# A change to a kernel

A Trainium2 kernel in raw Bass. Each change is traced through the code before it is run; then its result is given, and at the end why.

## The inputs

The reference program's inputs, by name, type and shape:

~~~text
L0_attn_x: float32 [1, 2048, 128]
L0_attn_time_decay: float32 [128, 1]
L0_attn_time_first: float32 [128, 1]
L0_attn_time_mix: float32 [1, 1, 128]
L0_attn_Wk: float32 [128, 128]
L0_attn_Wv: float32 [128, 128]
L0_attn_Wr: float32 [128, 128]
L0_attn_Wo: float32 [128, 128]
L0_ffn_Wg: float32 [128, 8]
L0_ffn_bg: float32 [8]
L0_ffn_W1: float32 [8, 128, 512]
L0_ffn_b1: float32 [8, 512]
L0_ffn_W2: float32 [8, 512, 128]
L0_ffn_b2: float32 [8, 128]
L0_ffn_Ws1: float32 [1, 128, 512]
L0_ffn_bs1: float32 [1, 512]
L0_ffn_Ws2: float32 [1, 512, 128]
L0_ffn_bs2: float32 [1, 128]
L0_c: float32 [1, 128]
L0_wmod: float32 [128, 768]
L1_attn_Wq: float32 [128, 128]
L1_attn_bq: float32 [128]
L1_attn_Wk: float32 [128, 128]
L1_attn_bk: float32 [128]
L1_attn_Wv: float32 [128, 128]
L1_attn_bv: float32 [128]
L1_ffn_router_w: float32 [8, 128]
L1_ffn_wg: float32 [8, 128, 512]
L1_ffn_wu: float32 [8, 128, 512]
L1_ffn_wd: float32 [8, 512, 128]
L1_c: float32 [1, 128]
L1_wmod: float32 [128, 768]
~~~

## The kernel

This version passes the check below. Parts that the changes do not touch are left out, as marked.

~~~python
from contextlib import ExitStack, contextmanager
import concourse.bass as bass
from concourse import mybir
F32 = mybir.dt.float32
BF16 = mybir.dt.bfloat16
I32 = mybir.dt.int32
ALU = mybir.AluOpType
ACT = mybir.ActivationFunctionType
AX = mybir.AxisListType
D = 128
NT = 2048
TB = 512
NB = NT // TB
NTILE = NT // 128
E = 8
F = 512
FC = F // 128
H = 16
DK = D // H
# ... lines 20 to 29 left out
NCAND = 2 ** ROUND_BITS - 1
# ... lines 31 to 33 left out
XW = 256
XT = 2 * NT // XW + E - 1
XB = 4
XG = 6
NCHUNK = 2 * XT
WX = F + FC * D + FC + D
TD, TF, TM, C0, C1, BQ, BK = range(7)
SA, CA, GA, SB, CB, GB = range(6)
class Shared:
# ... lines 43 to 52 stand in the diff
        last = dve.bn_aggr(S.moments[:, 4 * b + u, :], S.stats[:, 4 * b + u, :])
    last.then_inc(S.ln_moments, 1)
# ... lines 55 to 61 left out
def rows_normal(eng, S, k, b):
    eng.wait_ge(S.ln_root, NB * k + b + 1)
    for u in range(4):
        t = 4 * b + u
        last = eng.tensor_scalar(S.hn[:, t, :], S.x_tok[:, t, :], S.moments[:, t, 0:1], S.inv_sd[:, t:t + 1], ALU.subtract, ALU.mult)
    last.then_inc(S.hn_ready, 1)
def rows_turn(pe, S, k, b, bank):
    n = NB * k + b + 1
    pe.wait_ge(S.hn_ready, n)
    if n > 2:
        pe.wait_ge(S.h_ready, n - 2)
    for u in range(4):
        last = pe.transpose(bank[:, blk(u, 128)], S.hn[:, 4 * b + u, :], S.ident)
    last.then_inc(S.hn_turned, 1)
# ... lines 76 to 80 left out
    def link(ins):
        S.linked += 1
        ins.then_inc(S.link_sem, 1)
        eng.wait_ge(S.link_sem, S.linked)
    return link
def router_block(pe, S, logits_ps, router_w, k, b, done):
    pe.wait_ge(S.h_ready, NB * k + b + 1)
    for u in range(4):
        t = 4 * b + u
        last = pe.matmul(logits_ps[:, blk(t, E)], h_tile(S, k, t), router_w, start=True, stop=True)
    last.then_inc(done, 1)
def stage_mix(nc, S, A):
    with ExitStack() as ctx:
        sb = lambda n, s, d=F32: ctx.enter_context(nc.sbuf_tensor(n, s, d))
        ps = lambda n: ctx.enter_context(nc.psum_tensor(n, [128, TB], F32))
# ... lines 96 to 98 left out
        w_out = sb("w_out", [128, D])
        small = sb("small", [128, 16])
# ... lines 101 to 115 stand in the diff
        logits_ps, mod_ps = ps("logits0"), ps("mod_ps")
        decay, first, one_m_tm = small[:, 0:1], small[:, 1:2], small[:, 2:3]
        silu_c, c_exp = small[:, 4:6], small[:, 6:8]
        mods = S.mod[:, :].rearrange("p (l m) -> p l m", l=2)
        sem = S.sem
        w_in, wmix_in, c_exped, silu_done, mod_mm = sem("w_in"), sem("wmix_in"), sem("c_exped"), sem("silu_done"), sem("mod_mm")
# ... lines 122 to 128 stand in the diff
        def _(pool):
# ... lines 130 to 132 left out
            def bound_k(b):
                pool.wait_ge(k_copied, b + 1)
# ... lines 135 to 159 stand in the diff
            sp.dma_start(S.cols[:, :], A["cols"]).then_inc(S.cols_in, 16)
            sp.dma_start(S.x_tok[:, blk(0, 4), :], A["x_rows"][:, blk(0, 4), :]).then_inc(S.x_in[0], 16)
            sp.dma_start(wmod[:, 0, 0:2 * D], A["wmod"][:, 0, 0:2 * D]).then_inc(w_in, 16)
            sp.dma_start(S.consts[:, 0:128], A["consts"][:, 0:128]).then_inc(S.ident_in, 16)
            for b in range(1, NB):
                sp.dma_start(S.x_tok[:, blk(b, 4), :], A["x_rows"][:, blk(b, 4), :]).then_inc(S.x_in[b], 16)
# ... lines 166 to 168 left out
            sp.dma_start(S.wr0[:, :], A["wg0"]).then_inc(S.rest_in, 16)
# ... lines 170 to 175 stand in the diff
                             S.hn[:, blk(b, 4), :]).then_inc(S.h_stored, 16)
        @block.tensor
        def _(pe):
# ... lines 179 to 188 left out
            def kvr(b):
                pe.wait_ge(S.h_ready, b + 1)
                for j, bank in enumerate((k_ps, v_ps, r_ps)):
                    if b:
                        pe.wait_ge((k_copied, kv_done, r_read)[j], b)
# ... lines 194 to 204 stand in the diff
            pe.wait_ge(S.rest_in, 64)
# ... lines 206 to 212 left out
            for n, j in enumerate((GA, GB, 6 + GB)):
                last = pe.matmul(mod_ps[:, 128 + 128 * n:256 + 128 * n], S.mod[:, j:j + 1].to_broadcast([128, 128]), S.ident,
                                 start=True, stop=True)
# ... lines 216 to 229 stand in the diff
            act.activation(c_exp, S.cols[:, C0:C1 + 1], ACT.Exp, scale=-1.0).then_inc(c_exped, 1)
            act.activation(first, S.cols[:, TF:TF + 1], ACT.Exp).then_inc(coef, 1)
            act.activation(decay, S.cols[:, TD:TD + 1], ACT.Exp).then_inc(coef, 1)
            act.wait_ge(coef, 2)
            act.activation(decay, decay, ACT.Exp, scale=-1.0).then_inc(coef, 1)
            act.wait_ge(S.one_set, 1)
# ... lines 236 to 266 stand in the diff
            dve.memset(sum_kv[:, 0:1], 0.0)
            dve.memset(sum_k[:, 0:1], 0.0)
            link(dve.memset(decay_row[:, :], 0.0))
# ... lines 270 to 276 left out
            def stats(b):
# ... lines 278 to 308 left out
            def out_weights():
# ... lines 310 to 356 stand in the diff
def top2_vector(dve, S, link, R, layer):
    wide = lambda a: a.unsqueeze(2).to_broadcast([128, NTILE, E])
    rev = S.rev.unsqueeze(1).to_broadcast([128, NTILE, E])
# ... lines 360 to 365 left out
    def pick(src, top, hot):
# ... lines 367 to 383 left out
        self.top1 = sb(f"rt{k}_top1", [128, NTILE])
        self.top2 = sb(f"rt{k}_top2", [128, NTILE])
def stage_gelu_moe(nc, S, A):
    with ExitStack() as ctx:
# ... lines 388 to 395 stand in the diff
        hit = sb("hit0", [128, 128])
        rank = sb("rank0", [128, 128])
        count = sb("count0", [128, 1])
# ... lines 399 to 405 left out
        slot_part = sb("slot_part0", [128, 2, NTILE], I32)
        slot_chunk = sb("slot_chunk0", [128, 2, NTILE], I32)
        part_f = sb("part_f0", [128, 2, NTILE])
        chunk_f = sb("chunk_f0", [128, 2, NTILE])
        in_chunk = sb("in_chunk0", [128, 2, NTILE, NCHUNK])
        tagged = sb("tagged0", [128, 2, NTILE, 2, NCHUNK])
        row_f = sb("row_f0", [128, 2, NCHUNK])
        gates = sb("gates0", [128, NCHUNK])
        from_row = sb("from_row0", [128, NCHUNK], I32)
# ... lines 415 to 421 stand in the diff
        hid_sb = sb("hid_sb", [128, FC, TB])
        hid = [S.sd[:, blk(f)] for f in range(FC)] + [hid_sb[:, f, :] for f in range(FC)]
        in_part = S.y_tok
# ... lines 425 to 428 left out
        turn_ps, slot_ps = aside[:, 128:256], aside[:, 256:384]
        offset_ps, total_ps, start_ps, passed_ps = aside[:, 384:385], aside[:, 385:386], aside[:, 386:387], aside[:, 388:388 + XT + XB]
        map_ps = aside[:, 416:416 + 2 * NCHUNK]
        part_iota, chunk_iota = maps[:, 0:128], maps[:, 128:128 + NCHUNK]
# ... lines 433 to 469 stand in the diff
            def turn_sel():
                pe.wait_ge(sorted_0, 1)
                pe.transpose(turn_ps, R.gate[:, :, :].rearrange("p e c -> p (e c)"), S.ident).then_inc(turned_0, 1)
# ... lines 473 to 482 left out
            def turn_slots():
                pe.wait_ge(sorted_0, 2)
                pe.wait_ge(w_row_ready, 1)
# ... lines 486 to 492 stand in the diff
                if n == 3:
# ... lines 494 to 600 left out
        def _(dve):
# ... lines 602 to 631 left out
                link(dve.tensor_reduce(slot_f[:, k, :], R.p[:, :, :], AX.X, ALU.add))
# ... lines 633 to 639 stand in the diff
                x = S.x_tok[:, blk(b, 4), :]
                dve.tensor_tensor(x, x, shared_ps[b % 3][:, :].rearrange("p (t d) -> p t d", d=D), ALU.add).then_inc(shared_read, 1)
            wide_c = lambda a, n: a.unsqueeze(2).to_broadcast([128, n, NCHUNK])
            for k, top in enumerate((R.top1, R.top2)):
                link(dve.tensor_tensor(in_chunk[:, k, :, :], wide_c(chunk_f[:, k, :], NTILE),
# ... lines 645 to 654 stand in the diff
            link(dve.scalar_tensor_tensor(row_f[:, 0, :], row_ps, 0.0, spare_row, ALU.is_equal, ALU.mult))
# ... lines 656 to 689 left out
        def _(pool):
# ... lines 691 to 699 left out
            def scatter(t):
                pool.wait_ge(y_scaled, t + 1)
# ... lines 702 to 707 stand in the diff
                gather(t)
            for t in range(XT):
# ... lines 710 to 712 left out
Q_PARTS = (0, 0, 0, 1, 1, 2)
K_PARTS = (0, 1, 2, 0, 1, 0)
KP = DK * len(Q_PARTS)
KM = KP + 3
VW = DK + 1
HEAD_B = 64
def stage_qkv(nc, S, A):
# ... lines 720 to 747 stand in the diff
                    sp.dma_start(A["qk_parts"][j].rearrange("s d h t -> (d h) s t")[:, :, blk(b)],
# ... lines 749 to 755 stand in the diff
                    n = 2 * b + j
                    if n >= 2:
                        pe.wait_ge(rest_done, n - 1)
                    pe.matmul(qk_ps[j][:, :], wqkv[:, j, :], h_block(S, 2, b), start=True, stop=True).then_inc(qk_mm, 1)
# ... lines 760 to 764 left out
            def place(b):
                for j in range(2):
                    pe.wait_ge(part3, 2 * b + j + 1)
                    for p in range(2):
                        n = 4 * b + 2 * j + p
                        if n >= 2:
                            pe.wait_ge(placed, n - 1)
                        for s in range(3):
                            last = pe.matmul(pick_ps[n % 2][0:HEAD_B + KP, :], pick[:, j, p, s, :], parts[:, b % 2, j, s, :],
                                             start=(s == 0), stop=(s == 2))
                        last.then_inc(picked, 1)
# ... lines 776 to 779 left out
# ... lines 780 to 786 stand in the diff
            place(1)
            project(3)
            place(2)
# ... lines 790 to 795 stand in the diff
                act.activation(h_block(S, 2, b), turn_ps[b % 2][:, :], ACT.Identity, bias=S.mod[:, 6 + SA:7 + SA],
                               scale=S.mod[:, 6 + CA:7 + CA]).then_inc(S.h_ready, 1)
            def place(b):
                for j, op in enumerate((S.qop, S.kop)):
                    for p in range(2):
                        n = 4 * b + 2 * j + p
                        act.wait_ge(picked, n + 1)
                        rows = slice(0, HEAD_B + KP)
                        if j == 0:
                            act.activation(op[rows, p, blk(b)], pick_ps[n % 2][rows, :], ACT.Copy).then_inc(placed, 1)
                        else:
                            act.activation(op[rows, p, blk(b)], pick_ps[n % 2][rows, :], ACT.Identity,
                                           bias=one_col[rows, :]).then_inc(placed, 1)
# ... lines 809 to 834 left out
            place(NB - 1)
        @block.vector
# ... lines 837 to 843 stand in the diff
                link(dve.tensor_tensor(x, x, S.y_tok[0][:, blk(b, 4), :], ALU.add))
                dve.tensor_tensor(x, x, S.y_tok[1][:, blk(b, 4), :], ALU.add).then_inc(S.x_ready, 1)
                dve.wait_ge(S.x_ready, NB + b + 1)
                rows_stats(dve, S, 2, b)
            def split(b):
# ... lines 849 to 858 left out
                for j in range(2):
                    n = 2 * b + j
                    dve.wait_ge(part2, n + 1)
                    dve.tensor_tensor(parts[:, b % 2, j, 2, :], rest[:, b % 2, j, :], parts[:, b % 2, j, 1, :],
                                      ALU.subtract).then_inc(part3, 1)
            add_rows(0)
            add_rows(1)
            rows_normal(dve, S, 2, 0)
# ... lines 867 to 876 stand in the diff
# ... lines 877 to 880 left out
NU = len(UNITS)
TURN_DELAY = 3
HALVES = 2
# ... lines 884 to 890 left out
FIRST_STEP = [min(s for s, x in enumerate(STEPS) if x[0] == u) for u in range(NU)]
LAST_STEP = [max(s for s, x in enumerate(STEPS) if x[0] == u) for u in range(NU)]
# ... lines 893 to 912 left out
    copied, rows, turned, parts = [None] * NU, [None] * NU, [None] * NU, [None] * NU
# ... lines 914 to 1006 left out
def stage_attention(nc, S, A):
    with ExitStack() as ctx:
        sb = lambda n, s, d=F32: ctx.enter_context(nc.sbuf_tensor(n, s, d))
        ps = lambda n, s: ctx.enter_context(nc.psum_tensor(n, s, F32))
# ... lines 1011 to 1017 stand in the diff
# ... lines 1018 to 1020 left out
# ... lines 1021 to 1030 stand in the diff
        turn_ready, turn_done, max_stored = sem("turn_ready"), sem("turn_done"), sem("max_stored")
# ... lines 1032 to 1035 left out
        divided, o_turned, logits_done = sem("divided"), sem("o_turned"), sem("logits1")
        block = ctx.enter_context(nc.Block())
# ... lines 1038 to 1046 stand in the diff
                sp.dma_start(A["max_rows"][u].rearrange("a s p (r q) -> (a s p r) q", q=128),
# ... lines 1048 to 1057 left out
            def sums(u):
                g = UNITS[u][1]
                sp.wait_ge(o_out[0], 64 * (u // 2 + 1))
                sp.wait_ge(o_out[1], 64 * ((u + 1) // 2))
                sp.dma_start(num[:, blk(g)], A["attn_sums"][:, 0:DK, blk(g)]).then_inc(sums_in[g], 16)
                sp.dma_start(den[:, blk(g)], A["attn_sums"][:, DK:VW, blk(g)].to_broadcast([H, DK, TB])).then_inc(sums_in[g], 16)
            for kind, u in dma_order:
                if kind == 0:
                    max_rows(u)
                else:
# ... lines 1068 to 1070 left out
                    if u == 0:
                        sp.dma_start(A["slots"].bitcast(I32).rearrange("(e r) w -> r e w", e=E),
                                     A["empty_slots"].unsqueeze(1).to_broadcast([ST * 128, E, ROW])).then_inc(S.dram_init, 16)
                        sp.dma_start(A["y_sum"].bitcast(I32).rearrange("(c p) w -> p c w", p=128),
# ... lines 1075 to 1081 stand in the diff
            def rows_max(a):
                return slice(HEAD_B * a, HEAD_B * a + KM)
            loaded = set([0])
            def chunk(n):
# ... lines 1086 to 1092 left out
                bank = max_ps[n % 2]
# ... lines 1094 to 1141 left out
            def products(h):
                s, half = h // HALVES, h % HALVES
                u, kind, kt, off = STEPS[s]
                i, g = UNITS[u]
                first, end = s == FIRST_STEP[u], s == LAST_STEP[u]
                if half == 0:
                    if first and u:
                        pe.wait_ge(o_free, u)
                    pe.wait_ge(st_free, QUAD * (s + 1))
                if kind == "diag":
                    pieces = [(kt + r, 128 * r, 128 * (r + 1)) for r in (2 * half, 2 * half + 1)]
                else:
                    middle = (off + TB) // 2
                    pieces = [(kt, (off, middle)[half], (middle, TB)[half])]
                for k, (tile, start, stop) in enumerate(pieces):
                    for j in range(QUAD):
                        last = pe.matmul(o_ps[32 * j:32 * j + VW, start:stop], S.v_all[:, tile, QUAD * i + j, :],
                                         probs[:, s % NPROBS, j, start:stop], start=(first and half == 0 and k == 0),
                                         stop=(end and half == HALVES - 1))
                last.then_inc(probs_free, 1)
# ... lines 1162 to 1323 left out
def stage_swiglu_moe(nc, S, A):
    with ExitStack() as ctx:
        sb = lambda n, s, d=F32: ctx.enter_context(nc.sbuf_tensor(n, s, d))
        ps = lambda n: ctx.enter_context(nc.psum_tensor(n, [128, TB], F32))
        R = S.R1
        token_id = S.token_id
# ... lines 1330 to 1335 left out
        count = sb("count", [128, NCAND])
# ... lines 1337 to 1349 left out
        y_tok = sb("y_tok", [128, NTILE, D])
# ... lines 1351 to 1359 left out
        turn_ps = y_ps[1][:, 0:128]
# ... lines 1361 to 1363 left out
        sem = S.sem
# ... lines 1365 to 1594 left out
def build(nc, A):
    with ExitStack() as ctx:
        S = Shared()
        sb = lambda n, s, d=F32: ctx.enter_context(nc.sbuf_tensor(n, s, d))
        S.sem = lambda n: ctx.enter_context(nc.semaphore(n))
        S.x_tok = sb("x_tok", [128, NTILE, D])
        S.hn = sb("hn", [128, NTILE, D])
        S.hT = [sb(f"hT{n}", [128, NT + 1]) for n in range(2)]
        S.sd = sb("sd_s", [128, NT])
        S.xc = sb("xc_s", [128, NT])
        S.y_tok = [S.xc[:, :].rearrange("p (t d) -> p t d", d=D), sb("y_second", [128, NTILE, D])[:, :, :]]
        S.stats = sb("stats", [128, NTILE, 6])
# ... lines 1607 to 1613 stand in the diff
        S.cols = sb("cols_s", [128, 7])
        S.mod = sb("mod_s", [128, 12])
        S.mean_w = sb("mean_w", [128, 128])
        S.consts = sb("consts_s", [128, A["consts"].shape[1]])
        S.ident = S.consts[:, 0:128]
        S.same_expert = S.consts[:, 128:256]
        S.earlier_tile = S.consts[:, 256:384]
        S.rev = S.consts[:, 384:392]
        at = 393 + ROUNDS
        S.earlier_expert, S.tile_sizes = S.consts[:, at:at + 128], S.consts[:, at + 128:at + 128 + E]
        at += 128 + E
        S.tile_numbers, S.row_number = S.consts[:, at:at + XT + XB], S.consts[:, at + XT + XB:at + XT + XB + 1]
        S.last_expert_row = S.consts[:, at + XT + XB + 1:at + XT + XB + 2]
        S.bits = sb("bits", [128, (ROUNDS + 1) * NCAND], I32)
        S.cols_in, S.const_in, S.ident_in = S.sem("cols_in"), S.sem("const_in"), S.sem("ident_in")
        S.one_set, S.rest_in, S.h_stored = S.sem("one_set"), S.sem("rest_in"), S.sem("h_stored")
        S.to_exp, S.exped = S.sem("to_exp"), S.sem("exped")
        S.token_id = sb("token_id", [128, NTILE], I32)
        S.dram_init = S.sem("dram_init")
        S.link_sem, S.linked = S.sem("link"), 0
        S.y_in = [S.sem(f"y_in{b}") for b in range(NB)]
        S.x_ready, S.h_ready = S.sem("x_ready"), S.sem("h_ready")
        S.ln_stats, S.ln_moments, S.ln_eps, S.ln_root = S.sem("ln_stats"), S.sem("ln_moments"), S.sem("ln_eps"), S.sem("ln_root")
        S.hn_ready, S.hn_turned = S.sem("hn_ready"), S.sem("hn_turned")
        S.x_in = [S.sem(f"x_in{b}") for b in range(NB)]
        stage_mix(nc, S, A)
        S.kop = sb("kop", [128, NPAIR, NT], BF16)
        S.k_ones = S.sem("k_ones")
# ... lines 1642 to 1650 left out
def kernel(**inputs):
# ... lines 1652 to 1658 left out
    cc = np.ascontiguousarray
# ... lines 1660 to 1683 left out
    maps = np.concatenate([wide(part), wide(np.arange(NCHUNK)), 1 + 2 * NT + part[:, None] + 128 * np.arange(NCHUNK)[None, :],
                           1 + row_of, 1 + NT + row_of], axis=1).astype(f32)
# ... lines 1686 to 1705 left out
    A = {n: nc.dram_tensor(f"in_{n}", a.shape, F32, kind="ExternalInput").ap() for n, a in arrays.items()}
# ... lines 1707 to 1714 left out
        A[n] = nc.dram_tensor(f"in_{n}", a.shape, I32, kind="ExternalInput").ap()
    later_query = np.where(part[None, :] < part[:, None], -BIG, 0.0)
    arrays["causal_t"] = cc(np.stack([np.tile(later_query[:, None, :], (1, 4, 1)), np.tile(np.eye(128)[:, None, :], (1, 4, 1))], axis=1)
                            .astype(ml_dtypes.bfloat16))
    A["causal_t"] = nc.dram_tensor("in_causal_t", (128, 2, 4, 128), BF16, kind="ExternalInput").ap()
    pick = np.zeros((128, 2, 2, 3, HEAD_B + KP), ml_dtypes.bfloat16)
    for j, rows in enumerate((Q_PARTS, K_PARTS)):
# ... lines 1722 to 1727 left out
    A["pick"] = nc.dram_tensor("in_pick", pick.shape, BF16, kind="ExternalInput").ap()
    arrays["one_col"] = cc(((part % HEAD_B >= KP) & (part % HEAD_B < KM)).astype(f32)[:, None])
    A["one_col"] = nc.dram_tensor("in_one_col", (128, 1), F32, kind="ExternalInput").ap()
    A["h_rows0"] = nc.dram_tensor("h_rows0", (NT, D), F32, kind="Internal").ap()
    A["y_two0"] = nc.dram_tensor("y_two0", (1 + 2 * NT + NCHUNK * 128, D), F32, kind="Internal").ap()
    A["qk_parts"] = nc.dram_tensor("qk_parts", (2, 3, DK, H, NT), BF16, kind="Internal").ap()
# ... lines 1734 to 1741 left out
~~~

## The check

Each version is built for the chip and then run in the instruction-level simulator with its race detector on. The run must end, and the outputs must be finite and agree with the reference within bounds. A version can fail by a data race, a semaphore race, a deadlock, NaN or inf, wrong values, a read of memory that it has not written, or a refusal by the build. The simulator fills memory that was never written with NaN and refuses most reads of bytes that still belong to an earlier tile. The race detector takes semaphore waits and drains, with what follows from them, as order. Queue order serves between TensorE's matmuls and transposes, except in the row-tile case below; on another engine it does not order a compute instruction's write after an earlier compute instruction's read, whatever the distance. It also counts as data races, when nothing orders them, two engines on one PSUM bank and 32-partition quadrant, reads included; two matmuls from different row tiles of one tiling mode into one bank and quadrant; and two Pool instructions in which different Q7 cores both read or both write the same 16 partitions, the cores being counted from each operand's start partition. A wait on an engine's compute instruction covers its earlier compute instructions. Most reads of SBUF or PSUM bytes last written under another tensor's name are refused, padding included.

## Change 1, to the kernel above

~~~diff
--- before.py
+++ after.py
@@ -43,10 +43,11 @@
     pass
 def blk(b, n=TB):
     return slice(b * n, (b + 1) * n)
-def rows_stats(dve, S, k, b):
+def rows_stats(dve, S, k, b, bank=None):
     n = NB * k + b + 1
     for u in range(4):
-        last = dve.bn_stats(S.stats[:, 4 * b + u, :], S.x_tok[:, 4 * b + u, :])
+        rows = S.x_tok[:, 4 * b + u, :] if bank is None else bank[:, blk(u, 128)]
+        last = dve.bn_stats(S.stats[:, 4 * b + u, :], rows)
     last.then_inc(S.ln_stats, 1)
     dve.wait_ge(S.ln_stats, n)
     for u in range(4):
@@ -101,15 +102,16 @@
         k_raw = sb("k_raw", [128, 2, TB])
         kf = sb("kf", [128, 2, TB])
         k_exp = sb("k_exp", [128, 2, TB])
-        r_exp = sb("r_exp", [128, 2, TB])
+        r_exp = sb("r_exp", [128, TB])
         kv = sb("kv", [128, 2, TB])
         r_plus_1 = sb("r_plus_1", [128, 2, TB])
         sum_kv = sb("sum_kv", [128, NT + 1])
         sum_k = sb("sum_k", [128, NT + 1])
         decay_row = sb("decay_row", [128, TB])
-        kv_first = sb("kv_first", [128, TB])
-        wkv = sb("wkv", [128, TB])
-        wk = sb("wk", [128, TB])
+        kv_first = sb("kv_first", [128, 2, TB])
+        k_first = sb("k_first", [128, 2, TB])
+        wkv = sb("wkv", [128, 2, TB])
+        wk = sb("wk", [128, 2, TB])
         rwkv = sb("rwkv", [128, 2, TB])
         turn_ps = [ps("turn0"), ps("turn1")]
         k_ps, v_ps, r_ps, o_ps = ps("k_ps"), ps("v_ps"), ps("r_ps"), ps("o_ps")
@@ -122,7 +124,8 @@
         coef, kvr_ready, k_copied, kmin_done = sem("coef"), sem("kvr_ready"), sem("k_copied"), sem("kmin_done")
         mods_done, w_ready = sem("mods_done"), sem("w_ready")
         kr_exped, kv_done, r_read, rwkv_ready, o_ready = sem("kr_exped"), sem("kv_done"), sem("r_read"), sem("rwkv_ready"), sem("o_ready")
-        scanned, kv_firsted, wkv_ready, r_plus = sem("scanned"), sem("kv_firsted"), sem("wkv_ready"), sem("r_plus")
+        scanned, summed, kv_firsted, wkv_ready, r_plus = sem("scanned"), sem("summed"), sem("kv_firsted"), sem("wkv_ready"), sem("r_plus")
+        k_firsted, wk_added, wk_ready, x_placed = sem("k_firsted"), sem("wk_added"), sem("wk_ready"), sem("x_placed")
         logits_done = sem("logits0")
         block = ctx.enter_context(nc.Block())
         @block.gpsimd
@@ -135,25 +138,33 @@
                 if b >= 2:
                     pool.wait_ge(kr_exped, b - 1)
                 pool.tensor_scalar(kf[:, b % 2, :], k_raw[:, b % 2, :], 60.0, None, ALU.min).then_inc(kmin_done, 1)
-            def weigh_first(b):
-                pool.wait_ge(kv_done, b + 1)
-                pool.tensor_scalar(kv_first[:, :], kv[:, b % 2, :], first, None, ALU.mult).then_inc(kv_firsted, 1)
+            def weigh(b):
+                pool.wait_ge(k_firsted, b + 1)
+                pool.wait_ge(summed, b + 1)
+                if b >= 2:
+                    pool.wait_ge(rwkv_ready, b - 1)
+                pool.tensor_tensor(wk[:, b % 2, :], k_first[:, b % 2, :], sum_k[:, blk(b)], ALU.add).then_inc(wk_added, 1)
+                pool.wait_ge(wk_added, b + 1)
+                pool.wait_ge(r_plus, b + 1)
+                pool.tensor_tensor(wk[:, b % 2, :], wk[:, b % 2, :], r_plus_1[:, b % 2, :], ALU.mult).then_inc(wk_ready, 1)
             def add_before(b):
                 pool.wait_ge(kv_firsted, b + 1)
                 pool.wait_ge(scanned, b + 1)
-                if b:
-                    pool.wait_ge(rwkv_ready, b)
-                pool.tensor_tensor(wkv[:, :], kv_first[:, :], sum_kv[:, blk(b)], ALU.add).then_inc(wkv_ready, 1)
-            pool.wait_ge(coef, 3)
+                if b >= 2:
+                    pool.wait_ge(rwkv_ready, b - 1)
+                pool.tensor_tensor(wkv[:, b % 2, :], kv_first[:, b % 2, :], sum_kv[:, blk(b)], ALU.add).then_inc(wkv_ready, 1)
             bound_k(0)
+            bound_k(1)
+            weigh(0)
+            add_before(0)
             for b in range(NB):
-                weigh_first(b)
+                if b + 2 < NB:
+                    bound_k(b + 2)
                 if b + 1 < NB:
-                    bound_k(b + 1)
-                add_before(b)
+                    weigh(b + 1)
+                    add_before(b + 1)
                 if b:
                     rows_root(pool, S, 1, b - 1)
-                    rows_normal(pool, S, 1, b - 1)
             rows_root(pool, S, 1, NB - 1)
         @block.sync
         def _(sp):
@@ -170,6 +181,16 @@
             sp.dma_start(S.bgB[:, :], A["bg0"].to_broadcast([128, E])).then_inc(S.rest_in, 16)
             sp.dma_start(S.consts[:, 128:], A["consts"][:, 128:]).then_inc(S.const_in, 16)
             sp.dma_start(S.bits[:, :], A["bits"]).then_inc(S.const_in, 16)
+            sp.dma_start(S.ws[:, :], A["wx0"][E * 128:(E + 1) * 128, :]).then_inc(S.ws_in, 16)
+            sp.dma_start(S.b2s[:, :, :], A["bs2"]).then_inc(S.ws_in, 16)
+            sp.dma_start(S.maps[:, :], A["maps0"]).then_inc(S.ws_in, 16)
+            sp.dma_start(S.wqkv[:, :, :], A["wqkv"]).then_inc(S.qkv_in, 16)
+            sp.dma_start(S.bvB[:, :], A["bv"].to_broadcast([128, D])).then_inc(S.qkv_in, 16)
+            sp.dma_start(S.pick[:, :, :, :, :], A["pick"]).then_inc(S.qkv_in, 16)
+            sp.dma_start(S.one_col[:, :], A["one_col"]).then_inc(S.qkv_in, 16)
+            sp.dma_start(S.causal_t[:, :, :, :], A["causal_t"]).then_inc(S.causal_in, 16)
+            sp.dma_start(S.wr1[:, :], A["wr1"]).then_inc(S.causal_in, 16)
+            sp.dma_start(S.token_id[:, :], A["token_id"]).then_inc(S.causal_in, 16)
             for b in range(NB):
                 sp.wait_ge(S.hn_ready, NB + b + 1)
                 sp.dma_start(A["h_rows0"].rearrange("(p t) d -> p t d", t=NTILE)[:, blk(b, 4), :],
@@ -194,11 +215,13 @@
                     pe.matmul(bank[:, :], w_now[:, j, :], h_block(S, 0, b), start=True, stop=False)
                     pe.matmul(bank[:, :], w_before[:, j, :], S.hT[0][:, blk(b)], start=False, stop=True).then_inc(kvr_ready, 1)
             def out(b):
-                pe.wait_ge(rwkv_ready, b + 1)
                 if b:
                     pe.wait_ge(S.x_ready, b)
+                    pe.wait_ge(S.ln_stats, NB + b)
+                pe.matmul(o_ps[:, :], S.ident, S.x_tok[:, blk(b, 4), :], start=True, stop=False)
+                pe.wait_ge(rwkv_ready, b + 1)
                 for u in range(4):
-                    last = pe.matmul(o_ps[:, blk(u, 128)], rwkv[:, b % 2, blk(u, 128)], w_out[:, :], start=True, stop=True)
+                    last = pe.matmul(o_ps[:, blk(u, 128)], rwkv[:, b % 2, blk(u, 128)], w_out[:, :], start=False, stop=(u == 3))
                 last.then_inc(o_ready, 1)
             pe.wait_ge(w_ready, 2)
             kvr(0)
@@ -216,14 +239,16 @@
             last.then_inc(mod_mm, 1)
             pe.wait_ge(w_ready, 3)
             for b in range(NB):
-                if b and b + 1 < NB:
-                    kvr(b + 1)
+                if b + 2 < NB:
+                    kvr(b + 2)
+                if b >= 2:
+                    rows_turn(pe, S, 1, b - 2, turn_ps[b % 2])
                 out(b)
-                if b:
-                    rows_turn(pe, S, 1, b - 1, turn_ps[(b - 1) % 2])
-                    router_block(pe, S, logits_ps, S.wr0[:, :], 1, b - 1, logits_done)
-            rows_turn(pe, S, 1, NB - 1, turn_ps[(NB - 1) % 2])
-            router_block(pe, S, logits_ps, S.wr0[:, :], 1, NB - 1, logits_done)
+                if b >= 2:
+                    router_block(pe, S, logits_ps, S.wr0[:, :], 1, b - 2, logits_done)
+            for b in (NB - 2, NB - 1):
+                rows_turn(pe, S, 1, b, turn_ps[b % 2])
+                router_block(pe, S, logits_ps, S.wr0[:, :], 1, b, logits_done)
         @block.scalar
         def _(act):
             act.wait_ge(S.cols_in, 16)
@@ -236,31 +261,68 @@
             def place(k, b, scale, shift):
                 act.wait_ge(S.hn_turned, NB * k + b + 1)
                 act.activation(h_block(S, k, b), turn_ps[b % 2][:, :], ACT.Identity, bias=shift, scale=scale).then_inc(S.h_ready, 1)
-            def exponents(b):
+            def copy_k(b):
                 act.wait_ge(kvr_ready, 3 * b + 1)
                 if b >= 2:
-                    act.wait_ge(rwkv_ready, b - 1)
+                    act.wait_ge(kmin_done, b - 1)
                 act.activation(k_raw[:, b % 2, :], k_ps[:, :], ACT.Copy).then_inc(k_copied, 1)
+            def exp_k(b):
+                act.wait_ge(kmin_done, b + 1)
+                if b >= 2:
+                    act.wait_ge(summed, b - 1)
+                    act.wait_ge(kv_done, b - 1)
+                    act.wait_ge(wk_ready, b - 1)
+                act.activation(k_exp[:, b % 2, :], kf[:, b % 2, :], ACT.Exp).then_inc(kr_exped, 1)
+                act.wait_ge(kr_exped, b + 1)
+                act.activation(k_first[:, b % 2, :], k_exp[:, b % 2, :], ACT.Identity, bias=S.tiny[:, :], scale=first).then_inc(k_firsted, 1)
+            def exp_r(b):
                 act.wait_ge(kvr_ready, 3 * b + 3)
-                act.activation(r_exp[:, b % 2, :], r_ps[:, :], ACT.Exp, scale=-1.0).then_inc(r_read, 1)
+                if b:
+                    act.wait_ge(r_plus, b)
+                act.activation(r_exp[:, :], r_ps[:, :], ACT.Exp, scale=-1.0).then_inc(r_read, 1)
                 act.wait_ge(r_read, b + 1)
-                act.activation(r_plus_1[:, b % 2, :], r_exp[:, b % 2, :], ACT.Identity, bias=S.one[:, :]).then_inc(r_plus, 1)
-                act.wait_ge(kmin_done, b + 1)
-                act.activation(k_exp[:, b % 2, :], kf[:, b % 2, :], ACT.Exp).then_inc(kr_exped, 1)
+                if b >= 2:
+                    act.wait_ge(wk_ready, b - 1)
+                act.activation(r_plus_1[:, b % 2, :], r_exp[:, :], ACT.Identity, bias=S.one[:, :]).then_inc(r_plus, 1)
+            def weigh_first(b):
+                act.wait_ge(kv_done, b + 1)
+                if b >= 2:
+                    act.wait_ge(wkv_ready, b - 1)
+                act.activation(kv_first[:, b % 2, :], kv[:, b % 2, :], ACT.Identity, bias=S.zero[:, :], scale=first).then_inc(kv_firsted, 1)
+            def keep_x(b):
+                act.wait_ge(o_ready, b + 1)
+                act.activation(S.x_tok[:, blk(b, 4), :], o_ps[:, :].rearrange("p (t d) -> p t d", d=D), ACT.Copy).then_inc(S.x_ready, 1)
             act.wait_ge(mods_done, 2)
             for b in range(NB):
                 place(0, b, S.mod[:, CA:CA + 1], S.mod[:, SA:SA + 1])
-            exponents(0)
-            exponents(1)
+            act.wait_ge(coef, 3)
+            copy_k(0)
+            exp_k(0)
+            exp_r(0)
+            copy_k(1)
+            weigh_first(0)
+            exp_k(1)
+            exp_r(1)
             act.wait_ge(mods_done, 3)
             for b in range(NB):
+                if b + 1 < NB:
+                    weigh_first(b + 1)
                 if b + 2 < NB:
-                    exponents(b + 2)
+                    copy_k(b + 2)
+                if b >= 2:
+                    place(1, b - 2, S.mod[:, CB:CB + 1], S.mod[:, SB:SB + 1])
+                if b + 2 < NB:
+                    exp_k(b + 2)
+                    exp_r(b + 2)
+                keep_x(b)
+            for b in (NB - 2, NB - 1):
                 place(1, b, S.mod[:, CB:CB + 1], S.mod[:, SB:SB + 1])
         @block.vector
         def _(dve):
             link = make_link(dve, S)
             dve.memset(S.minus_half[:, :], -0.5)
+            dve.memset(S.zero[:, :], 0.0)
+            dve.memset(S.tiny[:, :], 1e-9)
             dve.memset(S.one[:, :], 1.0).then_inc(S.one_set, 1)
             dve.memset(S.mean_w[:, :], 1.0 / D)
             dve.memset(S.hT[0][:, 0:1], 0.0)
@@ -310,47 +372,49 @@
                 dve.wait_ge(mod_mm, 3)
                 link(dve.tensor_copy(S.gate_rows[:, :, :], mod_ps[:, 128:512].rearrange("p (g d) -> p g d", g=3)))
                 dve.tensor_tensor(w_out[:, :], wmix[:, 3, :], S.gate_rows[:, 0, :], ALU.mult).then_inc(w_ready, 1)
-            def products(b):
+            def sums(b):
+                new = slice(1 + b * TB, 1 + (b + 1) * TB)
                 dve.wait_ge(kr_exped, b + 1)
+                if b:
+                    dve.wait_ge(summed, b)
+                    dve.wait_ge(scanned, b)
+                dve.tensor_tensor_scan(sum_k[:, new], decay_row[:, :], k_exp[:, b % 2, :], sum_k[:, b * TB:b * TB + 1],
+                                       ALU.mult, ALU.add).then_inc(summed, 1)
                 dve.wait_ge(kvr_ready, 3 * b + 2)
+                if b >= 2:
+                    dve.wait_ge(kv_firsted, b - 1)
                 dve.tensor_tensor(kv[:, b % 2, :], k_exp[:, b % 2, :], v_ps[:, :], ALU.mult).then_inc(kv_done, 1)
                 dve.wait_ge(kv_done, b + 1)
-            def scans(b):
-                new = slice(1 + b * TB, 1 + (b + 1) * TB)
-                if b:
-                    dve.wait_ge(scanned, b)
                 dve.tensor_tensor_scan(sum_kv[:, new], decay_row[:, :], kv[:, b % 2, :], sum_kv[:, b * TB:b * TB + 1],
                                        ALU.mult, ALU.add).then_inc(scanned, 1)
-                link(dve.tensor_tensor_scan(sum_k[:, new], decay_row[:, :], k_exp[:, b % 2, :], sum_k[:, b * TB:b * TB + 1],
-                                            ALU.mult, ALU.add))
             def quotient(b):
-                link(dve.scalar_tensor_tensor(wk[:, :], k_exp[:, b % 2, :], first, sum_k[:, blk(b)], ALU.mult, ALU.add))
-                dve.wait_ge(r_plus, b + 1)
-                link(dve.scalar_tensor_tensor(wk[:, :], wk[:, :], 1e-9, r_plus_1[:, b % 2, :], ALU.add, ALU.mult))
-                link(dve.reciprocal(wk[:, :], wk[:, :]))
+                dve.wait_ge(wk_ready, b + 1)
+                link(dve.reciprocal(wk[:, b % 2, :], wk[:, b % 2, :]))
                 dve.wait_ge(wkv_ready, b + 1)
                 if b >= 2:
                     dve.wait_ge(o_ready, b - 1)
-                dve.tensor_tensor(rwkv[:, b % 2, :], wkv[:, :], wk[:, :], ALU.mult).then_inc(rwkv_ready, 1)
-                dve.wait_ge(rwkv_ready, b + 1)
-            def add_to_x(b):
+                dve.tensor_tensor(rwkv[:, b % 2, :], wkv[:, b % 2, :], wk[:, b % 2, :], ALU.mult).then_inc(rwkv_ready, 1)
+            def stats_again(b):
                 dve.wait_ge(o_ready, b + 1)
-                x = S.x_tok[:, blk(b, 4), :]
-                dve.tensor_tensor(x, x, o_ps[:, :].rearrange("p (t d) -> p t d", d=D), ALU.add).then_inc(S.x_ready, 1)
+                rows_stats(dve, S, 1, b, o_ps)
+            def normal_again(b):
                 dve.wait_ge(S.x_ready, b + 1)
-                rows_stats(dve, S, 1, b)
-            products(0)
-            scans(0)
+                rows_normal(dve, S, 1, b)
+            sums(0)
             modulations()
-            quotient(0)
+            sums(1)
             out_weights()
-            for b in range(1, NB):
-                products(b)
-                scans(b)
-                add_to_x(b - 1)
+            for b in range(NB):
+                if b and b + 1 < NB:
+                    sums(b + 1)
+                if b >= 2:
+                    normal_again(b - 2)
                 quotient(b)
-            add_to_x(NB - 1)
-            rows_normal(dve, S, 1, NB - 1)
+                if b:
+                    stats_again(b - 1)
+            normal_again(NB - 2)
+            stats_again(NB - 1)
+            normal_again(NB - 1)
             dve.wait_ge(logits_done, NB)
             link(dve.tensor_tensor(S.R0.p[:, :, :], logits_ps[:, 0:128].rearrange("p (t e) -> p t e", e=E),
                                    S.bgB[:, :].unsqueeze(1).to_broadcast([128, NTILE, E]), ALU.add))
@@ -388,8 +452,7 @@
         sb = lambda n, s, d=F32: ctx.enter_context(nc.sbuf_tensor(n, s, d))
         ps = lambda n: ctx.enter_context(nc.psum_tensor(n, [128, TB], F32))
         R = S.R0
-        maps = sb("maps0", [128, 128 + 2 * NCHUNK + 2 * NTILE])
-        b2s = sb("b2s", [1, 4, D])
+        maps, b2s, ws = S.maps, S.b2s, S.ws
         b2g = sb("b2g", [1, 4, D])
         one_row = sb("one_row", [1, 128])
         w2g = sb("w2g", [128, FC, D])
@@ -415,7 +478,6 @@
         to_row = sb("to_row0", [128, NCHUNK], I32)
         x_rows = sb("x_rows0", [128, XG, 2, D])
         x_slots = sb("x_slots0", [128, 3, XW])
-        ws = sb("w_shared", [128, WX])
         wx = [sb(f"wx_{p}", [128, WX]) for p in range(XB)]
         y_tmp = sb("y_tmp", [128, 2, D])
         y_rows = sb("y_rows0", [128, 3, 2, D])
@@ -433,37 +495,28 @@
         spare_row = maps[:, 128 + NCHUNK:128 + 2 * NCHUNK]
         row_tag = maps[:, 128 + 2 * NCHUNK:].rearrange("p (k t) -> p k t", k=2)
         sem = S.sem
-        ws_in, ws_gated = sem("ws_in"), sem("ws_gated")
+        ws_in, ws_gated = S.ws_in, sem("ws_gated")
         sorted_0, turned_0 = sem("sorted0"), sem("turned0")
         counted, totalled = sem("counted0"), sem("totalled0")
         w_row_ready = sem("w_row")
         tags_ready, mapped, rows_ready = sem("tags0"), sem("mapped0"), sem("rows_ready0")
+        part_ready, parts_of_1 = sem("part_ready"), sem("parts_of_1")
         wx_in = [sem(f"wx_in{p}") for p in range(XB)]
         x_in = [sem(f"x_in0_{p}") for p in range(XG)]
         x_turned, x_copied = sem("x_turned0"), sem("x_copied0")
         hid_ready, gelu_done = sem("hid_ready0"), sem("gelu0")
         shared_used, shared_read = sem("shared_used"), sem("shared_read")
         y_ready, y_based, y_scaled = sem("y_ready0"), sem("y_based0"), sem("y_scaled0")
-        y_out = [sem(f"y_out0_{p}") for p in range(3)]
+        y_out = S.y_out
         block = ctx.enter_context(nc.Block())
         @block.sync
         def _(sp):
-            sp.dma_start(ws[:, :], A["wx0"][E * 128:(E + 1) * 128, :]).then_inc(ws_in, 16)
-            sp.dma_start(b2s[:, :, :], A["bs2"]).then_inc(ws_in, 16)
-            sp.dma_start(maps[:, :], A["maps0"]).then_inc(ws_in, 16)
             sp.wait_ge(w_row_ready, 1)
             for t in range(XT):
                 if t >= XB:
                     sp.wait_ge(y_scaled, t - XB + 1)
                 row = sp.value_load(w_row[0:1, t:t + 1], min_val=0, max_val=(E - 1) * 128)
                 sp.dma_start(wx[t % XB][:, :], A["wx0"][bass.ds(row, 128), :]).then_inc(wx_in[t % XB], 16)
-            for p in range(3):
-                sp.wait_ge(y_out[p], 32 * len(range(p, XT, 3)))
-            for b in range(NB):
-                for k in range(2):
-                    sp.dma_start(S.y_tok[k][:, blk(b, 4), :],
-                                 A["y_two0"][1 + k * NT:1 + (k + 1) * NT, :].rearrange("(p t) d -> p t d", t=NTILE)[:, blk(b, 4), :]
-                                 ).then_inc(S.y_in[b], 16)
         @block.tensor
         def _(pe):
             pe.wait_ge(S.const_in, 32)
@@ -486,7 +539,9 @@
                 pe.transpose(slot_ps, rank[:, :], S.ident).then_inc(turned_0, 1)
             def maps_of(n):
                 k, half = n // 2, n % 2
-                pe.wait_ge(tags_ready, n + 1)
+                pe.wait_ge(tags_ready, min(n + 1, 3))
+                if k:
+                    pe.wait_ge(parts_of_1, half + 1)
                 for t in range(8 * half, 8 * half + 8):
                     last = pe.matmul(map_ps, in_part[k][:, t, :], tagged[:, k, t, :, :].rearrange("p a c -> p (a c)"),
                                      start=(n == 0 and t == 0), stop=(n == 3 and t == NTILE - 1))
@@ -633,7 +688,8 @@
             link(dve.tensor_copy(slot[:, :, :], slot_f[:, :, :]))
             link(dve.tensor_scalar(slot_part[:, :, :], slot[:, :, :], 127, None, ALU.bitwise_and))
             link(dve.tensor_scalar(slot_chunk[:, :, :], slot[:, :, :], 7, None, ALU.arith_shift_right))
-            link(dve.tensor_copy(part_f[:, :, :], slot_part[:, :, :]))
+            dve.tensor_copy(part_f[:, :, :], slot_part[:, :, :]).then_inc(part_ready, 1)
+            dve.wait_ge(part_ready, 1)
             link(dve.tensor_copy(chunk_f[:, :, :], slot_chunk[:, :, :]))
             def add_shared(b):
                 dve.wait_ge(shared_used, 4 * (b + 1))
@@ -645,10 +701,12 @@
                                        chunk_iota.unsqueeze(1).to_broadcast([128, NTILE, NCHUNK]), ALU.is_equal))
                 for c, tag in enumerate((row_tag[:, k, :], top[:, :])):
                     link(dve.tensor_tensor(tagged[:, k, :, c, :], in_chunk[:, k, :, :], wide_c(tag, NTILE), ALU.mult))
-                for half in range(2):
-                    ts = slice(8 * half, 8 * half + 8)
-                    dve.tensor_tensor(in_part[k][:, ts, :], part_f[:, k, ts].unsqueeze(2).to_broadcast([128, 8, 128]),
-                                      part_iota.unsqueeze(1).to_broadcast([128, 8, 128]), ALU.is_equal).then_inc(tags_ready, 1)
+                if k == 0:
+                    for half in range(2):
+                        ts = slice(8 * half, 8 * half + 8)
+                        dve.tensor_tensor(in_part[0][:, ts, :], part_f[:, 0, ts].unsqueeze(2).to_broadcast([128, 8, 128]),
+                                          part_iota.unsqueeze(1).to_broadcast([128, 8, 128]), ALU.is_equal).then_inc(tags_ready, 1)
+            dve.memset(count[:, :], 0.0).then_inc(tags_ready, 1)
             add_shared(0)
             dve.wait_ge(mapped, 1)
             row_ps, gate_ps = map_ps[:, 0:NCHUNK], map_ps[:, NCHUNK:2 * NCHUNK]
@@ -702,6 +760,11 @@
                 for c in range(2):
                     pool.indirect_dma_start(A["y_two0"], bass.IndirectOffsetOnAxis(to_row[:, 2 * t + c:2 * t + c + 1], 0),
                                             y_rows[:, t % 3, c, :], None).then_inc(y_out[t % 3], 16)
+            pool.wait_ge(part_ready, 1)
+            for half in range(2):
+                ts = slice(8 * half, 8 * half + 8)
+                pool.tensor_tensor(in_part[1][:, ts, :], part_f[:, 1, ts].unsqueeze(2).to_broadcast([128, 8, 128]),
+                                   part_iota.unsqueeze(1).to_broadcast([128, 8, 128]), ALU.is_equal).then_inc(parts_of_1, 1)
             pool.wait_ge(S.h_stored, 16 * NB)
             pool.wait_ge(rows_ready, 3)
             for t in range(XG - 1):
@@ -720,28 +783,29 @@
     with ExitStack() as ctx:
         sb = lambda n, s, d=F32: ctx.enter_context(nc.sbuf_tensor(n, s, d))
         ps = lambda n: ctx.enter_context(nc.psum_tensor(n, [128, TB], F32))
-        wqkv = sb("wqkv", [128, 3, D])
-        bvB = sb("bvB", [128, D])
+        wqkv, bvB, pick, one_col = S.wqkv, S.bvB, S.pick, S.one_col
         rest = sb("qk_rest", [128, 2, 2, TB])
         parts = sb("parts_sb", [128, 2, 2, 3, TB], BF16)
-        pick = sb("pick", [128, 2, 2, 3, HEAD_B + KP], BF16)
-        one_col = sb("one_col", [128, 1])
         turn_ps = [ps("turn3a"), ps("turn3b")]
         qk_ps = [ps("qk0"), ps("qk1")]
         v_ps = [ps("v0"), ps("v1")]
         pick_ps = [ps("pick0"), ps("pick1")]
         sem = S.sem
-        w_in, qk_mm, part1, rest_done, part2, part3 = (
-            sem("w_in3"), sem("qk_mm"), sem("part1"), sem("rest_done"), sem("part2"), sem("part3"))
-        pick_in, picked, placed = sem("pick_in"), sem("picked"), sem("placed")
+        qk_mm, part1, rest_done, part2, part3 = (
+            sem("qk_mm"), sem("part1"), sem("rest_done"), sem("part2"), sem("part3"))
+        picked, placed = sem("picked"), sem("placed")
         v_mm, v_done = sem("v_mm"), sem("v_done")
         block = ctx.enter_context(nc.Block())
+        def load_y(eng, k):
+            for p in range(3):
+                eng.wait_ge(S.y_out[p], 32 * len(range(p, XT, 3)))
+            for b in range(NB):
+                eng.dma_start(S.y_tok[k][:, blk(b, 4), :],
+                              A["y_two0"][1 + k * NT:1 + (k + 1) * NT, :].rearrange("(p t) d -> p t d", t=NTILE)[:, blk(b, 4), :]
+                              ).then_inc(S.y_in[b], 16)
         @block.sync
         def _(sp):
-            sp.dma_start(wqkv[:, :, :], A["wqkv"]).then_inc(w_in, 16)
-            sp.dma_start(bvB[:, :], A["bv"].to_broadcast([128, D])).then_inc(w_in, 16)
-            sp.dma_start(pick[:, :, :, :, :], A["pick"]).then_inc(pick_in, 16)
-            sp.dma_start(one_col[:, :], A["one_col"]).then_inc(pick_in, 16)
+            load_y(sp, 0)
             for b in range(NB):
                 for j in range(2):
                     sp.wait_ge(part3, 2 * b + j + 1)
@@ -749,7 +813,7 @@
                                  parts[:, b % 2, j, :, :]).then_inc(S.parts_out[b % 2], 16)
         @block.tensor
         def _(pe):
-            pe.wait_ge(w_in, 32)
+            pe.wait_ge(S.qkv_in, 64)
             def project(b):
                 pe.wait_ge(S.h_ready, 2 * NB + b + 1)
                 for j in range(2):
@@ -780,7 +844,6 @@
             project(0)
             turn(2)
             project(1)
-            pe.wait_ge(pick_in, 32)
             turn(3)
             place(0)
             project(2)
@@ -790,6 +853,7 @@
             place(3)
         @block.scalar
         def _(act):
+            load_y(act, 1)
             act.wait_ge(S.k_ones, NQ)
             def shift(b):
                 act.wait_ge(S.hn_turned, 2 * NB + b + 1)
@@ -837,7 +901,7 @@
         def _(dve):
             link = make_link(dve, S)
             dve.memset(S.v_all[:, :, :, DK:VW], 1.0)
-            dve.wait_ge(w_in, 32)
+            dve.wait_ge(S.qkv_in, 64)
             def add_rows(b):
                 dve.wait_ge(S.y_in[b], 32)
                 x = S.x_tok[:, blk(b, 4), :]
@@ -867,10 +931,10 @@
             add_rows(2)
             rows_normal(dve, S, 2, 1)
             add_rows(3)
+            rows_normal(dve, S, 2, 2)
             split(0)
-            rows_normal(dve, S, 2, 2)
+            rows_normal(dve, S, 2, 3)
             split(1)
-            rows_normal(dve, S, 2, 3)
             split(2)
             split(3)
         @block.gpsimd
@@ -1011,7 +1075,7 @@
         num, den = S.sd, S.hT[0]
         o_sb = S.xc[:, 0:2 * TB].rearrange("p (a t) -> p a t", a=2)
         chunk_max = sb("chunk_max", [128, 2, 4, NB + 1, 2, 2])
-        causal_t = sb("causal_t", [128, 2, 4, 128], BF16)
+        causal_t, wr1 = S.causal_t, S.wr1
         later, same = causal_t[:, 0, :, :], causal_t[:, 1, :, :]
         neg_max = sb("neg_max", [128, 2, 4, 2, 2])
         max_rest = sb("max_rest", [128, 4, 2, 2])
@@ -1021,10 +1085,9 @@
         max_ps = [ps(f"max{n}", [128, 2, TB]) for n in range(2)]
         st_ps = [ps(f"st{n}", [128, TB]) for n in range(3)]
         o_ps = ps("o_acc", [128, TB])
-        wr1 = sb("wr1", [128, E])
         o_turn_ps, h_turn_ps, logits_ps = max_ps[0][:, 0, :], max_ps[0][:, 1, :], max_ps[1][:, 0, 0:128]
         sem = S.sem
-        causal_in, o_zeroed = sem("causal_in"), sem("o_zeroed")
+        o_zeroed = sem("o_zeroed")
         ops_in = [None] + [sem(f"ops_in{i}") for i in range(1, NQ)]
         scores_ready, chunk_done = sem("scores_ready"), sem("chunk_done")
         neg_max_ready, split, parts_ready = sem("neg_max"), sem("max_split"), sem("max_parts")
@@ -1038,9 +1101,6 @@
         slots, dma_order, late = interleave()
         @block.sync
         def _(sp):
-            sp.dma_start(causal_t[:, :, :, :], A["causal_t"]).then_inc(causal_in, 16)
-            sp.dma_start(wr1[:, :], A["wr1"]).then_inc(causal_in, 16)
-            sp.dma_start(S.token_id[:, :], A["token_id"]).then_inc(causal_in, 16)
             def max_rows(u):
                 i, g = UNITS[u]
                 sp.wait_ge(turn_done, u + 1)
@@ -1075,7 +1135,7 @@
                                      A["empty_slots"][0:128, 0:D].unsqueeze(1).to_broadcast([128, NTILE + ST, D])).then_inc(S.dram_init, 16)
         @block.tensor
         def _(pe):
-            pe.wait_ge(causal_in, 48)
+            pe.wait_ge(S.causal_in, 48)
             pe.wait_ge(o_zeroed, 3)
             def rows(a):
                 return slice(HEAD_B * a, HEAD_B * a + KP)
@@ -1607,7 +1667,16 @@
         S.moments = sb("moments", [128, NTILE, 2])
         S.inv_sd = sb("inv_sd", [128, NTILE])
         S.minus_half = sb("minus_half", [128, 4])
-        S.one = sb("one", [128, 1])
+        S.one, S.zero, S.tiny = sb("one", [128, 1]), sb("zero", [128, 1]), sb("tiny", [128, 1])
+        S.ws, S.b2s = sb("w_shared", [128, WX]), sb("b2s", [1, 4, D])
+        S.maps = sb("maps0", [128, 128 + 2 * NCHUNK + 2 * NTILE])
+        S.wqkv, S.bvB = sb("wqkv", [128, 3, D]), sb("bvB", [128, D])
+        S.pick = sb("pick", [128, 2, 2, 3, HEAD_B + KP], BF16)
+        S.one_col = sb("one_col", [128, 1])
+        S.causal_t = sb("causal_t", [128, 2, 4, 128], BF16)
+        S.wr1 = sb("wr1", [128, E])
+        S.ws_in, S.qkv_in, S.causal_in = S.sem("ws_in"), S.sem("qkv_in"), S.sem("causal_in")
+        S.y_out = [S.sem(f"y_out0_{p}") for p in range(3)]
         S.gate_rows = sb("gate_rows", [128, 3, D])
         S.wr0, S.bgB = sb("wg0", [128, E]), sb("bgB", [128, E])
         S.R0, S.R1 = Routing(sb, 0), Routing(sb, 1)
~~~

### Trace

1. Hunks in order.
 - `rows_stats` gains `bank`, so `bn_stats` may read PSUM.
 - Mix buffers: `r_exp` becomes single; `kv_first`, `k_first`, `wkv` and `wk` become double. New semaphores are `summed`, `k_firsted`, `wk_added`, `wk_ready`; `x_placed` is unused in the printed lines.
 - Pool: `weigh` replaces `weigh_first`, and `rows_normal` leaves Pool.
 - Sync: ten loads move into the mix stage, on `S.ws_in`, `S.qkv_in`, `S.causal_in`.
 - PE: `out` first puts `x_tok` into `o_ps` through `S.ident`; turns lag by two blocks.
 - ACT: split exponent helpers, `weigh_first`, `keep_x`.
 - DVE: `sums`, `quotient`, `stats_again`, `normal_again`.
 - GELU stage: `in_part[1]` is built on Pool, and `tags_ready` gets a third increment from a memset of `count`.
 - QKV: `load_y` on SP and ACT, and the order of `split` and `rows_normal` changes.
 - Attention and `build`: names move to `S`.

2. Is there a cycle in the mix pipeline? First trip: `sums(0)` needs `kr_exped` 1, which needs `kmin_done` 1 from `bound_k(0)`. `weigh(0)` needs `k_firsted` 1, `summed` 1, `r_plus` 1; `weigh_first(0)` needs `kv_done` 1. `bound_k(1)` needs `k_copied` 2, and `copy_k(1)` follows `exp_r(0)`, which needs nothing from Pool. PE's `kvr(2)` needs `k_copied`, `kv_done`, `r_read` at 2, all given before ACT's main loop or by `sums(1)`.

3. Middle trip, b=2. ACT: `weigh_first(3)` needs `kv_done` 4, from DVE `sums(3)`, whose `kr_exped` 4 came in ACT trip 1. `place(1, 0)` needs `hn_turned` 5, from PE `rows_turn(1,0)`, from `normal_again(0)`, from `ln_root` 5, which Pool gives after `add_before(2)`. That needs `kv_firsted` 3 from ACT trip 1. `out(2)` needs `x_ready` 2 and `ln_stats` 6; `stats_again(1)` follows `quotient(2)`, whose `wk_ready` 3 is from Pool trip 1. Last trip: `out(3)` needs `x_ready` 3 and `ln_stats` 7, both fed by `o_ready` 3. Every chain ends, so no hang here.

4. Are the reused halves guarded? `k_exp[b % 2]` is rewritten after `summed`, `kv_done`, `wk_ready` at b-1; `wk_ready` covers the reader of `k_first`. `kv` waits on `kv_firsted` b-1, `kv_first` on `wkv_ready` b-1, `wk` and `wkv` on `rwkv_ready` b-1, `r_plus_1` on `wk_ready` b-1, `r_exp` on `r_plus` b. `k_raw` waits on `kmin_done` b-1, and `kf` in `bound_k` on `kr_exped` b-1. Each rewrite follows its reader.

5. The constants: `S.zero` and `S.tiny` are set before the memset that carries `S.one_set`; ACT waits `S.one_set`, and a wait on an engine's compute instruction covers its earlier compute instructions. `first` comes under `coef`, waited to 3 on ACT.

6. Does the accumulation in `o_ps` keep its sums? The first matmul has `start=True` over all 512 columns, and the four that follow use `start=False` on 128 columns each. The Trainium skill's PSUM page says that a first matmul clears the bits of the whole 2 KiB bank and that later ones without the flag add where the bit is set; one group is open, so the result is x plus the product. The values hold.

7. Who reads `o_ps` after `o_ready`? ACT: `act.wait_ge(o_ready, b + 1)` then `act.activation(S.x_tok[...], o_ps[:, :]..., ACT.Copy).then_inc(S.x_ready, 1)`. DVE: `dve.wait_ge(o_ready, b + 1)` then `rows_stats(dve, S, 1, b, o_ps)`, whose `bn_stats` reads `bank[:, blk(u, 128)]`. Both read all 128 partitions of one bank. The old DVE code added and took statistics on one engine, from SBUF after `S.x_ready`; that wait is gone ahead of `bn_stats`, remaining only in `normal_again`.

8. Does some other chain order the two reads? For b=0, DVE instructions before `stats_again(0)` are `sums(2)` and `quotient(1)`. `sums(2)` waits `kr_exped` 3 and `kv_firsted` 1; `exp_k(2)` precedes `keep_x(0)` on ACT, so `kr_exped` 3 says nothing about `keep_x(0)`. `quotient(1)` waits `wk_ready` 2 and `wkv_ready` 2, which lead back to `exp_k(1)` and `weigh_first(1)`, again earlier on ACT. PE gives only `o_ready` 1 before this point, since `out(1)` itself waits for both readers. The other direction: `keep_x(0)` waits only `o_ready` 1, and ACT's waits before it (`kmin_done` 3, `summed` 1, `kv_done` 2, `wk_ready` 1, `r_plus` 2) all precede the statistics.

9. Middle and last trips. For b=1, `normal_again(0)` waits `x_ready` 1, which covers only `keep_x(0)`; `sums(3)` waits `kr_exped` 4, from before `keep_x(1)`. For b=3, `normal_again(2)` waits `x_ready` 3 and then `stats_again(3)` waits `o_ready` 4, the same event that releases `keep_x(3)`. Nothing orders the pair in any trip. The PSUM page of the Trainium skill states that ScalarE reading with VectorE reading one bank and quadrant raises the collision too, and the check counts reads. This is a bank conflict.

10. Remaining places. `S.y_in[b]` gets 16 from SP and 16 from ACT, and the wait is for 32. `S.qkv_in` gets four loads for 64, `S.causal_in` three for 48. Both queues wait on `S.y_out` before loading `A["y_two0"]`. `maps_of` waits for `parts_of_1`, which Pool raises per half. `ws_in` is waited in left-out lines.

11. Space: about 13 KiB moves to buffers that live through all stages, and the mix buffers grow. The total cannot be formed from the printed lines, which leaves a small chance of a refusal by the build.

12. Weighing: the pair of unordered reads of `o_ps` by ACT and DVE occurs in all four blocks and is independent of timing for a detector that goes by waits. No deadlock or wrong sum was found ahead of it. The forecast is a data race, of the PSUM bank kind, in the mix stage.

Verdict before the run: it fails with a data race (chance of passing: 5 in 100).

### Result

The version was refused by the build.

~~~text
AssertionError: tensor_tensor on nc.gpsimd: is_equal with in0 dt.float32, in1 dt.float32 and out dt.float32 has no Pool-engine datapath: with a floating-point out the Pool engine runs only pow, or add, subtract and mult on floating-point inputs (neuron-cc: NCC_IBIR766 "the Pool engine only supports pow/add/subtract/mult for float TensorTensor", or NCC_IXCG966 / NCC_IXCG083 when in0 is a 32- or 64-bit integer); use nc.vector.tensor_tensor
  line 1808, in kernel: build(nc, A)
  line 1711, in build: stage_gelu_moe(nc, S, A)
  line 747, in stage_gelu_moe: @block.gpsimd
  line 766, in _: pool.tensor_tensor(in_part[1][:, ts, :], part_f[:, 1, ts].unsqueeze(2).to_broadcast([128, 8, 128]),
~~~

## Trying a fix

The message refuses `pool.tensor_tensor(in_part[1][:, ts, :], ...)`: `ALU.is_equal` on two float32 inputs with a float32 output has no Pool datapath, where a float tensor_tensor may only do pow, add, subtract or mult. The change moved this compare from DVE to Pool unchanged. The other printed Pool tensor_tensor calls add or multiply. A repair must compare otherwise; `part_f` holds one value per partition and tile, so `tensor_scalar` with that column as its scalar keeps the work on Pool, whereas DVE would undo it. The refusal also stopped the build before the race of steps 7 to 9 could show: `keep_x` and `stats_again` read `o_ps` unordered. `keep_x` therefore waits for `S.ln_stats` at `NB + b + 1`; the reverse order would delay the statistics behind the copy.

~~~diff
--- before.py
+++ after.py
@@ -291,4 +291,5 @@
                 act.activation(kv_first[:, b % 2, :], kv[:, b % 2, :], ACT.Identity, bias=S.zero[:, :], scale=first).then_inc(kv_firsted, 1)
             def keep_x(b):
+                act.wait_ge(S.ln_stats, NB + b + 1)
                 act.wait_ge(o_ready, b + 1)
                 act.activation(S.x_tok[:, blk(b, 4), :], o_ps[:, :].rearrange("p (t d) -> p t d", d=D), ACT.Copy).then_inc(S.x_ready, 1)
@@ -763,7 +764,7 @@
             pool.wait_ge(part_ready, 1)
             for half in range(2):
-                ts = slice(8 * half, 8 * half + 8)
-                pool.tensor_tensor(in_part[1][:, ts, :], part_f[:, 1, ts].unsqueeze(2).to_broadcast([128, 8, 128]),
-                                   part_iota.unsqueeze(1).to_broadcast([128, 8, 128]), ALU.is_equal).then_inc(parts_of_1, 1)
+                for t in range(8 * half, 8 * half + 8):
+                    last = pool.tensor_scalar(in_part[1][:, t, :], part_iota, part_f[:, 1, t:t + 1], None, ALU.is_equal)
+                last.then_inc(parts_of_1, 1)
             pool.wait_ge(S.h_stored, 16 * NB)
             pool.wait_ge(rows_ready, 3)
~~~

Pool `tensor_scalar` already runs with `ALU.min`, and the refusal names only tensor_tensor, so `is_equal` is likely accepted; that is the main risk. Each half still raises `parts_of_1` once. The new ACT wait closes no cycle: `stats_again(b)` needs `weigh_first(b + 1)` and `exp_k(b + 2)`, both ahead of `keep_x(b)`, and `x_ready` only up to `b`. A further race in left-out lines or the SBUF total may still show. Chance of passing: 62 in 100.

The patched version passed the check.

The patched version passes, so Pool accepts `tensor_scalar` with `is_equal`, and no cycle, race or space refusal is left; it was not run on a chip. The patch cures the refusal for the check. It gives up the overlap of `keep_x` with the four `bn_stats` of `stats_again`, which read the same bank of `o_ps`; the `bn_aggr` instructions may still overlap it. No run tested that wait alone, so the race stays argued from the code. The compare stays on Pool, as 16 instructions in place of two.

## Why change 1 failed

The deciding rule comes from the message and concerns `tensor_tensor` alone: on Pool the legality of a compare depends on the instruction form and the dtypes as well as on the ALU operation. It is applied while the kernel is built, so no semaphore or schedule enters into it. Before the change both compares were issued on `dve`, and that protected them.

For the second fault the rule is the check's: two engines may not touch one PSUM bank and quadrant unordered, reads included. Before, only DVE read `o_ps`.

On a chip. The build refuses this version, so no program exists and nothing reaches a chip.

On a chip. The build refuses this version, so no program exists and nothing reaches a chip.

The trace in hindsight. Step 10 is where the trace went wrong. Step 1 had listed that `in_part[1]` is built on Pool, but step 10 took it up only as "`maps_of` waits for `parts_of_1`, which Pool raises per half", and checked the count, assuming that the operation itself was legal. The printed `ALU.is_equal`, the engine name `pool` and the F32 defaults of `in_part`, `part_f` and `S.maps` were enough for someone who knows Pool's list of operations. The list itself comes from the message. The trace never tested a new Pool operand or operation; the add and mult in `weigh` are on the allowed list.

Step 12 ranked a schedule fault first, though a refusal while building comes before any run. The pair of reads in steps 7 to 9 is unordered by the printed code and falls under the stated check, but no run showed it: the first version stopped in the build, and the patched version already orders the two.

Step 11's "about 13 KiB" is low: the moved tiles come to 14,500 bytes per partition, about 14.2 KiB. The refusal for space that it allowed for did not come in the patched version. Step 1 says that `k_first` becomes double, but the diff adds it as a new buffer.

To carry over. When a change moves an elementwise instruction to Pool, check its instruction form, its ALU operation and the dtypes of both inputs and the output against what Pool runs, before tracing its semaphores: a float32 `tensor_tensor` with `is_equal` is refused there, while a `tensor_scalar` with `is_equal` was accepted.
